# A change to a kernel

A Trainium2 kernel in Tile for eight cores. Each change is traced through the code before it is run; then its result is given, and at the end why.

## The inputs

From the reference program:

~~~python
kernel_name = 'mk_hybrid_d1_jaxref_r8_6378d1'
~~~

The reference program's inputs, by name, type and shape, before any split over the cores:

~~~text
L0_attn_a_x: bfloat16 [2, 1024, 512]
L0_attn_a_bv_q: bfloat16 [4, 128]
L0_attn_a_bv_k: bfloat16 [4, 128]
L0_attn_a_bv_v: bfloat16 [4, 128]
L0_attn_b_Wqkv: bfloat16 [512, 544]
L0_attn_b_Wo: bfloat16 [512, 512]
L0_ffn_weight: bfloat16 [512, 512]
L0_ffn_bias: bfloat16 [512]
L0_ffn_gate_w: bfloat16 [8, 512]
L0_ffn_in_channel_scale: bfloat16 [8, 512]
L0_ffn_out_channel_scale: bfloat16 [8, 512]
~~~

## The kernel

This version passes the check below. Parts that the changes do not touch are left out, as marked.

~~~python
import numpy as np
import ml_dtypes
import concourse.bass as bass
from concourse import mybir
BF = mybir.dt.bfloat16
F32 = mybir.dt.float32
I32 = mybir.dt.int32
AF = mybir.ActivationFunctionType
OP = mybir.AluOpType
AX = mybir.AxisListType
EPS = 1e-5
NEG = -1e30
QLIM2 = 225.0
KLIM2 = 16.0
GROUPS = [list(range(8))]
def input_shard_spec():
    return {"L0_attn_a_x": ("core_a", None, None)}
def _tables():
    bf = ml_dtypes.bfloat16
    own = np.zeros((8, 128, 800), np.float32)
    for pid in range(8):
        j = pid % 4
# ... lines 23 to 38 left out
    rr = np.zeros((128, 4, 32))
# ... lines 40 to 47 left out
    sm = np.zeros((128, 8, 128))
# ... lines 49 to 75 left out
def kernel(tc, ins, outs):
# ... lines 77 to 90 left out
    ) as pgen:
        pidg = nc.gpsimd.partition_id()
        own = sb.tile([128, 800], BF, name="own")
        nc.gpsimd.dma_start(out=own[:], in_=own_d[bass.ds(pidg, 1)].squeeze(0))
        pidv = nc.vector.partition_id()
        b4v = nc.vector.snap((pidv // 4) * 4)
        jv = nc.vector.snap(pidv % 4)
        pida = nc.scalar.partition_id()
        b4a = nc.scalar.snap((pida // 4) * 4)
        x = sb.tile([128, 8, 512], BF, name="x")
        com = sb.tile([128, 4356], BF, name="com")
        xr = x_in[0].rearrange("(n p) d -> p n d", p=128)
        nc.sync.dma_start(out=x[:, 0:1], in_=xr[:, 0:1])
        nc.scalar.dma_start(out=x[:, 1:2], in_=xr[:, 1:2])
        nc.sync.dma_start(out=x[:, 2:4], in_=xr[:, 2:4])
        nc.scalar.dma_start(out=com[:, 0:260], in_=com_d[:, 0:260])
        idf = sb.tile([128, 130], F32, name="idf")
        bvr = sb.tile([4, 3, 128], BF, name="bvr")
        for i, k in enumerate("qkv"):
            nc.sync.dma_start(out=bvr[:, i], in_=ins["L0_attn_a_bv_" + k][:, :])
        nc.scalar.dma_start(out=idf[:], in_=idf_d[:, :])
        gwr = sb.tile([8, 512], BF, name="gwr")
        nc.sync.dma_start(out=gwr[:], in_=ins["L0_ffn_gate_w"][:, :])
        nc.sync.dma_start(out=x[:, 4:6], in_=xr[:, 4:6])
        nc.sync.dma_start(out=x[:, 6:8], in_=xr[:, 6:8])
        wraw = sb.tile([128, 4, 512], BF, name="wraw")
        nc.sync.dma_start(out=wraw[:], in_=ins["L0_ffn_weight"][:, :].rearrange("(n p) d -> p n d", p=128))
        wqr = sb.tile([128, 4, 544], BF, name="wqr")
        nc.sync.dma_start(out=wqr[:], in_=ins["L0_attn_b_Wqkv"][:, :].rearrange("(n p) d -> p n d", p=128))
        bir = sb.tile([4, 128], BF, name="bir")
        nc.sync.dma_start(out=bir[:], in_=ins["L0_ffn_bias"][:].rearrange("(b p) -> b p", b=4))
        ics = sb.tile([8, 512], BF, name="ics")
        nc.sync.dma_start(out=ics[:], in_=ins["L0_ffn_in_channel_scale"][:, :])
        ocs = sb.tile([8, 512], BF, name="ocs")
        nc.sync.dma_start(out=ocs[:], in_=ins["L0_ffn_out_channel_scale"][:, :])
        nc.sync.dma_start(out=com[:, 260:4356], in_=com_d[:, 260:4356])
        wo = sb.tile([128, 4, 512], BF, name="wo")
        nc.sync.dma_start(out=wo[:], in_=ins["L0_attn_b_Wo"][:, :].rearrange("(n p) c -> p n c", p=128))
        bib = sb.tile([128, 512], BF, name="bib")
        nc.sync.dma_start(out=bib[:], in_=ins["L0_ffn_bias"][:].partition_broadcast(128))
        ident = com[:, 0:128]
        RM = com[:, 128:256].rearrange("p (a b) -> p a b", a=4)
        gsel = com[:, 256:260]
        KC = com[:, 260:1284].rearrange("p (k c) -> p k c", k=8)
        QC = com[:, 1284:3332].rearrange("p (f m q) -> p f m q", f=2, m=8)
        SELM = com[0:32, 3332:4356].rearrange("p (m c) -> p m c", m=8)
        SEL = own[:, 0:32]
        LB = own[:, 32:160]
        LA = own[:, 160:288]
        MASKN = own[:, 288:800]
        nhalf = sb.tile([128, 8], F32, name="nhalf")
        nc.gpsimd.memset(nhalf[:], -0.5)
        onesb = sb.tile([128, 128], BF, name="onesb")
        nc.vector.memset(onesb[:], 1.0)
        ones512 = sb.tile([128, 128], BF, name="ones512")
        nc.vector.memset(ones512[:], 1.0 / 512.0)
        onesf = sb.tile([128, 1], F32, name="onesf")
        nc.vector.memset(onesf[:], 1.0)
        wqp = sb.tile([128, 4, 32, 32], BF, name="wqp")
        wkv = sb.tile([128, 4, 4, 32], BF, name="wkv")
        kvc = sb.tile([128, 4, 32], BF, name="kvc")
        rmask = idf[:, 128:129]
        kmask = idf[:, 129:130]
        VA = sb.tile([128, 8, 32], BF, name="VA")
        nc.gpsimd.memset(VA[:], 1.0)
        wz = sb.tile([128, 512], BF, name="wz")
        nc.vector.memset(wz[:], 0.0)
        scratch = pav.tile([128, 512], F32, name="scratch", tag="av")
        def warm(n, src):
            for _ in range(n):
                nc.tensor.matmul(scratch[:], lhsT=wz[:, 0:128], rhs=src, start=True, stop=True)
        def gen(shape, dt=F32, name="g"):
            return pgen.tile(shape, dt, name=name, tag="gen")
        xn = sb.tile([128, 8, 512], BF, name="xn")
        kT = sb.tile([128, 4, 8, 128], BF, name="kT")
        qT = sb.tile([128, 4, 2, 128], BF, name="qT")
        xqT = sb.tile([128, 4, 2, 128], BF, name="xqT")
        ab = sb.tile([4, 3], F32, name="ab")
        bsg = sb.tile([4, 3, 128], F32, name="bsg")
        cT = sb.tile([128, 3, 4], F32, name="cT")
        tiny = sb.tile([4, 1], F32, name="tiny")
        nc.vector.memset(tiny[:], 1.2e-38)
        al4 = sb.tile([4, 3, 4], F32, name="al4")
        def binds():
            nc.scalar.activation(bsg[:], bvr[:], AF.Sign, bias=tiny[:])
            junk = sb.tile([4, 128], F32, name="junk")
            for i in range(3):
# ... lines 178 to 188 left out
        SC = 4.0 * 128 ** (-0.5) / 2.0
        def ln0(hf):
            st = []
            for t2 in range(0, 4, 2):
                bs = wk.tile([128, 2, 6], F32, name="bs")
                mv = wk.tile([128, 2, 2], F32, name="mv")
                for t in range(2):
                    nc.vector.bn_stats(bs[:, t], x[:, 4 * hf + t2 + t])
                for t in range(2):
                    nc.vector.bn_aggr(mv[:, t], bs[:, t])
                ve = wk.tile([128, 2], F32, name="ve0")
                nc.vector.tensor_scalar(ve[:], mv[:, :, 1], EPS, None, op0=OP.add)
                r = wk.tile([128, 2], F32, name="r0")
                nc.gpsimd.tensor_tensor(r[:], ve[:], nhalf[:, 0:2], op=OP.pow)
                st.append((mv, r))
                yield
            for t2 in range(0, 4, 2):
                mv, r = st[t2 // 2]
                kb = 4 * hf + t2
                nm = wk.tile([128, 2], F32, name="nm0")
                nc.vector.scalar_tensor_tensor(nm[:], mv[:, :, 0], -1.0, r[:], op0=OP.mult, op1=OP.mult)
                for t in range(2):
                    if hf == 0:
                        nc.vector.tensor_scalar(xn[:, kb + t], x[:, kb + t], r[:, t : t + 1], nm[:, t : t + 1], op0=OP.mult, op1=OP.add)
                    else:
                        nc.scalar.activation(xn[:, kb + t], x[:, kb + t], AF.Identity, scale=r[:, t : t + 1], bias=nm[:, t : t + 1])
                yield
                pk = psc.tile([128, 2, 4, 128], BF, name="pk", tag="sc")
                for t in range(2):
                    for h in range(4):
                        nc.tensor.transpose(pk[:, t, h], xn[:, kb + t, 128 * h : 128 * h + 128], ident)
                if hf == 0:
                    warm(2, xn[:, kb + 1])
                yield
                kv2 = kT[:, :, kb : kb + 2].rearrange("p h t c -> p t h c")
                if (t2 == 0) == (hf == 0):
                    nc.scalar.copy(kv2, pk[:])
                else:
                    nc.vector.tensor_copy(kv2, pk[:])
                yield
        def attnA(hf, res):
# ... lines 230 to 235 left out
            acc = pav.tile([128, 4, 128], F32, name="acc", tag="av")
            nkb = 4 * hf + 4
            first = [True]
            prev = None
            def sums(info, P):
                for z in range(2):
                    kb, q0, n = info[z]
                    for h in range(4):
                        vh = xn[:, kb, 128 * h : 128 * h + 128]
                        nc.tensor.matmul(acc[:, h, q0:128], lhsT=vh, rhs=onesb[:, 0:n], start=first[0], stop=False, skip_group_check=True)
                        first[0] = False
                        nc.tensor.matmul(acc[:, h, q0:128], lhsT=vh, rhs=P[:, z, h * n : h * n + n], start=False, stop=(kb == nkb - 1), skip_group_check=True)
            yield
            for kb2 in range(0, nkb, 2):
                ps = psc.tile([128, 2, 512], F32, name="psA", tag="sc")
                P = pp.tile([128, 2, 512], BF, name="PA", tag="P")
# ... lines 252 to 265 left out
                else:
                    for z in range(2):
                        w = 4 * info[z][2]
                        nc.scalar.activation(P[:, z, 0:w], ps[:, z, 0:w], AF.Tanh, scale=SC)
                if prev is not None:
                    sums(*prev)
                prev = (info, P)
                if kb2 == 0:
                    pr = gen([128, 4, 4, 32])
                    for t in range(4):
                        for h in range(4):
                            nc.tensor.matmul(pr[:, h, t], lhsT=x[:, 4 * hf + t, 128 * h : 128 * h + 128], rhs=SEL, start=(t == 0 and h == 0), stop=True, skip_group_check=True)
                    nc.scalar.copy(xqT[:, :, hf], pr[:].rearrange("p h t i -> p h (t i)"))
                yield
            sums(*prev)
            x1 = wk.tile([128, 4, 128], BF, name="x1")
            for h in range(4):
                nc.vector.scalar_tensor_tensor(x1[:, h], acc[:, h], cT[:, 2, h : h + 1], xqT[:, h, hf], op0=OP.mult, op1=OP.add)
            res.append(x1)
            yield
        wbT = sb.tile([128, 4, 512], BF, name="wbT")
        gw1 = sb.tile([128, 4, 8], BF, name="gw1")
        biT = sb.tile([128, 4], F32, name="biT")
        wm = sb.tile([128, 544], BF, name="wm")
        def prep_gate():
            gs = sb.tile([8, 1], F32, name="gs")
            gwc = sb.tile([8, 512], BF, name="gwc")
            nc.scalar.activation(gwc[:], gwr[:], AF.Copy, scale=-1.0 / 512.0, accum_out=gs[:])
            nc.scalar.activation(gwc[:], gwr[:], AF.Identity, bias=gs[:])
            yield
            pg = gen([128, 5, 8], BF)
            for b in range(4):
                nc.tensor.transpose(pg[:, b], gwc[:, 128 * b : 128 * b + 128], ident[0:8, 0:8])
            nc.tensor.transpose(pg[:, 4, 0:4], bir[:], ident[0:4, 0:4])
            nc.vector.tensor_copy(gw1[:], pg[:, 0:4])
            nc.vector.tensor_copy(biT[:], pg[:, 4, 0:4])
            yield
        def prep_w():
            for hb in range(4):
                pw = gen([128, 4, 128], BF)
                for ob in range(4):
                    nc.tensor.transpose(pw[:, ob], wraw[:, ob, 128 * hb : 128 * hb + 128], ident)
                nc.scalar.activation(wbT[:, hb], pw[:].rearrange("p a b -> p (a b)"), AF.Sign)
                if hb % 2 == 1:
                    yield
        def win(t, c0):
            return bass.AP(t.tensor, t.offset + c0, [list(t.ap[0]), [16, 16], [1, 32]])
        def prep_qkv():
            pm = gen([128, 512])
            pm2 = gen([128, 32])
# ... lines 316 to 324 left out
            yield
        def prep_win(eng, mh, b):
            eng.tensor_tensor(wqp[:, b, 16 * mh : 16 * mh + 16], win(wqr[:, b], 256 * mh), win(wm[:], 256 * mh), op=OP.subtract)
        def stats(xT, cols, n, wn):
            st = gen([128, 18], name="st")
            for b in range(4):
                nc.tensor.matmul(st[:, 0:1], lhsT=xT[:, b], rhs=ones512[:, 0:1], start=(b == 0), stop=(b == 3))
            for b in range(4):
                nc.tensor.matmul(st[:, 2 : 2 + n], lhsT=xT[:, b], rhs=cols(b), start=(b == 0), stop=(b == 3))
            sq = wk.tile([128, 4, 128], BF, name="sq")
            nc.vector.tensor_tensor(sq[:], xT[:], xT[:], op=OP.mult)
            for b in range(4):
                nc.tensor.matmul(st[:, 1:2], lhsT=sq[:, b], rhs=ones512[:, 0:1], start=(b == 0), stop=(b == 3))
            warm(wn, sq[:].rearrange("p a b -> p (a b)"))
            ss = wk.tile([128, 18], F32, name="ss")
            nc.vector.tensor_copy(ss[:, 0 : 2 + n], st[:, 0 : 2 + n])
            nv = wk.tile([128, 2], F32, name="nv")
            nc.vector.scalar_tensor_tensor(nv[:, 0:1], ss[:, 0:1], ss[:, 0:1], ss[:, 1:2], op0=OP.mult, op1=OP.subtract)
            nc.vector.tensor_scalar(nv[:, 1:2], nv[:, 0:1], -1.0, EPS, op0=OP.mult, op1=OP.add)
            r = wk.tile([128, 1], F32, name="r")
            nc.gpsimd.tensor_tensor(r[:], nv[:, 1:2], nhalf[:, 0:1], op=OP.pow)
            return ss, r
        def ffn(xT, natural, res, wn=0):
            pm = gen([128, 128], name="pm")
            for b in range(4):
                nc.tensor.matmul(pm[:], lhsT=ones512[:], rhs=xT[:, b], start=(b == 0), stop=(b == 3))
            pms = wk.tile([128, 128], F32, name="pms")
            nc.scalar.copy(pms[:], pm[:])
            ss, r = stats(xT, lambda b: gw1[:, b], 8, wn)
            yield
            mx = wk.tile([128, 1], F32, name="mx")
            nc.vector.reduce_max(mx[:], ss[:, 2:10], axis=AX.X)
            sd = wk.tile([128, 8], F32, name="sd")
            nc.vector.tensor_scalar(sd[:], ss[:, 2:10], mx[:], None, op0=OP.subtract)
            e = wk.tile([128, 8], F32, name="e")
            sm = wk.tile([128, 2], F32, name="sm")
            nc.scalar.activation(e[:], sd[:], AF.Exp, scale=r[:], accum_out=sm[:, 0:1])
            xc = wk.tile([128, 4, 128], BF, name="xc")
            nc.vector.tensor_tensor(xc[:], xT[:], pms[:].unsqueeze(1).to_broadcast([128, 4, 128]), op=OP.subtract)
            if natural:
# ... lines 365 to 367 left out
                xpb = wk.tile([128, 512], BF, name="xpb")
# ... lines 369 to 371 left out
            rt = wk.tile([128, 2, 8], BF, name="rt")
# ... lines 373 to 377 left out
            rT = wk.tile([8, 2, 128], BF, name="rT")
            nc.vector.tensor_copy(rT[:], prt[:])
            yield
            if not natural:
                xpb = wk.tile([128, 4, 128], BF, name="xpbT")
# ... lines 383 to 387 left out
            hT = wk.tile([128, 4, 128], BF, name="hT")
# ... lines 389 to 395 left out
            osc = wk.tile([128, 4, 128], F32, name="osc")
# ... lines 397 to 402 left out
            else:
                for ob in range(4):
                    for b in range(4):
                        nc.tensor.matmul(pmn[:, ob], lhsT=wbT[:, b, 128 * ob : 128 * ob + 128], rhs=hT[:, b], start=(b == 0), stop=(b == 3))
            t = wk.tile([128, 4, 128], BF, name="t")
            nc.vector.tensor_tensor(t[:], pmn[:], osc[:], op=OP.mult)
            x2 = wk.tile([128, 4, 128], BF, name="x2n" if natural else "x2")
            nc.vector.tensor_tensor(
                x2[:].rearrange("p a b -> p (a b)"),
                t[:].rearrange("p a b -> p (a b)"),
                xpb[:] if natural else xpb[:].rearrange("p a b -> p (a b)"),
                op=OP.add,
            )
            res.append(x2)
            yield
        QT = sb.tile([128, 2, 8, 128], BF, name="QT")
        KV = [sb.tile([128, 130], BF, name=f"KV{i}") for i in range(2)]
        EV = [sb.tile([128, 8, 130], BF, name=f"EV{i}") for i in range(2)]
        KU = sb.tile([128, 8, 128], BF, name="KU")
        VT = sb.tile([32, 8, 128], BF, name="VT")
        vv = sb.tile([128, 2, 2], F32, name="vv")
        flag = [sb.tile([1, 1], I32, name=f"flag{i}") for i in range(2)]
        kmax = [None, None]
        def qkv(hf, xT, wn=0):
            pkv = gen([128, 128], name="pkv")
            for b in range(4):
                nc.tensor.matmul(pkv[:], lhsT=wkv[:, b].rearrange("p g c -> p (g c)"), rhs=xT[:, b], start=(b == 0), stop=(b == 3))
            pks = wk.tile([128, 128], F32, name="pks")
            nc.scalar.copy(pks[:], pkv[:])
            ss, r = stats(xT, lambda b: kvc[:, b, 0:16], 16, wn)
            yield
            kn = wk.tile([128, 16], F32, name="kn")
            nc.vector.tensor_scalar(kn[:], ss[:, 2:18], r[:], 0.25, op0=OP.mult, op1=OP.mult)
            k2 = wk.tile([128, 16], F32, name="k2")
            nc.vector.tensor_tensor(k2[:], kn[:], kn[:], op=OP.mult)
            ks = wk.tile([128, 1], F32, name="ks")
            nc.vector.reduce_sum(ks[:], k2[:], axis=AX.X)
            nc.vector.tensor_copy(KV[hf][:, 128:130], ks[:].to_broadcast([128, 2]))
            prb = gen([128, 128], name="prb")
            nc.tensor.matmul(prb[:], lhsT=r[:].to_broadcast([128, 128]), rhs=idf[:, 0:128], start=True, stop=True)
            rb = wk.tile([128, 2, 128], F32, name="rb")
            nc.scalar.copy(rb[:, 0], prb[:])
            nc.scalar.activation(rb[:, 1], prb[:], AF.Copy, scale=rmask)
            nc.vector.tensor_tensor(KV[hf][:, 0:128], pks[:], rb[:, 0], op=OP.mult)
            with tc.collective(replica_groups=GROUPS, shared_outs=[EV[hf][:]], sems=1) as cc:
                (recv,) = cc.sems
                inc = cc.remote_dma_broadcast_einops(EV[hf][:], KV[hf][:], remote_sem=recv, repeat="R p f -> S p R f")
                cc.wait_inc(recv, inc, acquire=[EV[hf][:]])
            yield
            for mh in range(2):
                pq = gen([128, 4, 128], name="pq")
                for m in range(4):
                    for b in range(4):
                        h = 16 * mh + 4 * m
                        w = wqp[:, b, h : h + 4].rearrange("p g c -> p (g c)")
                        nc.tensor.matmul(pq[:, m], lhsT=w, rhs=xT[:, b], start=(b == 0), stop=(b == 3))
                ms = slice(4 * mh, 4 * mh + 4)
                nc.vector.tensor_tensor(QT[:, hf, ms], pq[:], rb[:, 1].unsqueeze(1).to_broadcast([128, 4, 128]), op=OP.mult)
                nc.vector.tensor_tensor(QT[:, hf, ms], QT[:, hf, ms], QC[:, hf, ms], op=OP.add)
                yield
            q2 = wk.tile([128, 8, 128], BF, name="q2")
            if hf == 0:
                nc.scalar.activation(q2[:], QT[:, hf], AF.Square)
            else:
                nc.gpsimd.tensor_tensor(q2[:], QT[:, hf], QT[:, hf], op=OP.mult)
            yield
            src = EV[hf][:, bass.ds(b4v, 4), 0:128].rearrange("p j (k i) -> p k j i", k=4)
            ks4 = slice(4 * hf, 4 * hf + 4)
            for k in range(4):
                nc.vector.scalar_tensor_tensor(
                    KU[:, 4 * hf + k].rearrange("p (j i) -> p j i", j=4), src[:, k], kmask, KC[:, 4 * hf + k].rearrange("p (j i) -> p j i", j=4),
                    op0=OP.mult, op1=OP.add,
                )
            km = wk.tile([128, 1], F32, name="km")
            nc.vector.reduce_max(km[:], EV[hf][:, :, 128:129], axis=AX.XY)
            if hf == 1:
                nc.vector.tensor_tensor(km[:], km[:], kmax[0][:], op=OP.max)
            kmax[hf] = km
            nc.vector.tensor_scalar(vv[:, hf, 1:2], km[:], KLIM2, None, op0=OP.is_gt)
            srcv = EV[hf][0:32, bass.ds(b4a, 4), 0:128].rearrange("p j (k i) -> p k j i", k=4)
            nc.scalar.copy(VT[:, ks4].rearrange("p k (j i) -> p k j i", j=4), srcv)
            yield
            pn = gen([128, 8, 4], name="pn")
            for m in range(8):
                nc.tensor.matmul(pn[:, m], lhsT=q2[:, m], rhs=gsel, start=(m == 0), stop=True, skip_group_check=True)
            qm = wk.tile([128, 1], F32, name="qm")
            nc.vector.reduce_max(qm[:], pn[:].rearrange("p a b -> p (a b)"), axis=AX.X)
            nc.vector.tensor_scalar(vv[:, hf, 0:1], qm[:], QLIM2, None, op0=OP.is_gt)
            pf = gen([1, 2], name="pf")
            nc.tensor.matmul(pf[:], lhsT=onesf[:], rhs=vv[:, hf], start=True, stop=True)
            fs = wk.tile([1, 1], F32, name="fs")
            nc.vector.reduce_sum(fs[:], pf[:], axis=AX.X)
            nc.vector.tensor_copy(flag[hf][:], fs[:])
            pv = gen([128, 4, 32], BF, name="pv")
            for k in range(4):
                nc.tensor.transpose(pv[:, k], VT[:, 4 * hf + k], ident[0:32, 0:32])
            nc.vector.tensor_copy(VA[:, ks4, 0:16], pv[:, :, 16:32])
            yield
        def guard(hf):
            fv = nc.values_load(flag[hf][0:1, 0:1], engines=[mybir.EngineType.PE, mybir.EngineType.DVE], min_val=0, max_val=256)
            with tc.If(fv > 0):
                mx = wk.tile([128, 32, 2], F32, name="mxn")
                for c in range(hf + 1):
                    for h in range(32):
                        m, g = h // 4, h % 4
                        rows = slice(32 * g, 32 * g + 32)
                        pt = psc.tile([128, 2, 512], F32, name="pt", tag="sc")
                        nc.tensor.matmul(
                            pt[:, 0], lhsT=QT[rows, hf, m], rhs=KU[rows, 4 * c : 4 * c + 4].rearrange("p k q -> p (k q)"), start=True, stop=True
                        )
                        if c == hf:
                            sm = wk.tile([128, 512], F32, name="smn")
                            nc.vector.tensor_tensor(sm[:], pt[:, 0], MASKN, op=OP.add)
                            nc.vector.reduce_max(mx[:, h, c : c + 1], sm[:], axis=AX.X)
                        else:
                            nc.vector.reduce_max(mx[:, h, c : c + 1], pt[:, 0], axis=AX.X)
                if hf == 1:
                    nc.vector.tensor_tensor(mx[:, :, 0], mx[:, :, 0], mx[:, :, 1], op=OP.max)
                nm = wk.tile([128, 32], BF, name="nmn")
                nc.vector.tensor_scalar(nm[:], mx[:, :, 0], -1.0, None, op0=OP.mult)
                ptn = gen([32, 128], BF, name="ptn")
                nc.tensor.transpose(ptn[:], nm[:], ident)
                nmT = wk.tile([32, 128], BF, name="nmT")
                nc.vector.tensor_copy(nmT[:], ptn[:])
                for mh in range(2):
                    pmx = gen([128, 4, 128], name="pmx")
                    for m in range(4):
                        nc.tensor.matmul(pmx[:, m], lhsT=SELM[:, 4 * mh + m], rhs=nmT[:], start=True, stop=True)
                    ms = slice(4 * mh, 4 * mh + 4)
                    nc.vector.tensor_tensor(QT[:, hf, ms], QT[:, hf, ms], pmx[:], op=OP.add)
        def attnB(hf, res):
            av = [pav.tile([128, 4, 128], F32, name=f"av{u}", tag="av") for u in range(2)]
            last_kb = 4 * hf + 3
            items = []
            for kb in range(4 * hf + 4):
                q0 = max(0, 32 * (kb - 4 * hf))
                items += [(kb, q0, m0, m1) for m0, m1 in ([(0, 4), (4, 8)] if q0 < 64 else [(0, 8)])]
            def scores(it):
                kb, q0, m0, m1 = it
                n = 128 - q0
                w = (m1 - m0) * n
                diag = kb >= 4 * hf
                Ps = []
                for gp in range(2):
                    ps = psc.tile([128, 2, 512], F32, name="psB", tag="sc")
                    for z in range(2):
                        rows = slice(64 * gp + 32 * z, 64 * gp + 32 * z + 32)
                        nc.tensor.matmul(
                            ps[:, z, 0:w].rearrange("p (m q) -> p m q", q=n), lhsT=KU[rows, kb], rhs=QT[rows, hf, m0:m1, q0:128], start=True, stop=not diag, skip_group_check=True
                        )
                    if diag:
                        for z in range(2):
                            rows = slice(64 * gp + 32 * z, 64 * gp + 32 * z + 32)
                            for ma in range(m0, m1, 4):
                                pv = ps[:, z, 0:w].rearrange("p (m q) -> p m q", q=n)[:, ma - m0 : ma - m0 + 4, 0:32]
                                nc.tensor.matmul(pv, lhsT=LB[rows], rhs=RM[rows], start=False, stop=True, skip_group_check=True)
                    P = pp.tile([128, 2, 512], BF, name="PB", tag="P")
                    nc.scalar.activation(P[:, :, 0:w], ps[:, :, 0:w], AF.Exp)
                    Ps.append(P)
                return Ps
            def values(it, Ps):
                kb, q0, m0, m1 = it
                n = 128 - q0
                for ma in range(m0, m1, 4):
                    for g in range(4):
                        nc.tensor.matmul(
                            av[ma // 4][32 * g : 32 * g + 32, :, q0:128],
                            lhsT=VA[:, kb],
                            rhs=Ps[g // 2][:, g % 2, (ma - m0) * n : (ma - m0 + 4) * n].rearrange("p (m q) -> p m q", q=n),
                            start=(kb == 0),
                            stop=(kb == last_kb),
                            skip_group_check=True,
                        )
            prev = None
            for it in items:
                Ps = scores(it)
                if prev is not None:
                    values(*prev)
                prev = (it, Ps)
                yield
            values(*prev)
            res.append(av)
            yield
        def post(av, x2, res):
            pT = gen([128, 8, 4, 32], BF, name="pT")
            for mh in range(2):
                ar = wk.tile([128, 4, 128], BF, name=f"ar{mh}")
                if mh == 0:
                    nc.vector.tensor_copy(ar[:], av[mh][:])
                else:
                    nc.scalar.copy(ar[:], av[mh][:])
                for m in range(4):
                    nc.tensor.transpose(pT[:, 4 * mh + m].rearrange("p a b -> p (a b)"), ar[:, m], ident)
            rec = wk.tile([128, 8, 4], F32, name="rec")
            nc.vector.reciprocal(rec[:], pT[:, :, :, 16])
            at = wk.tile([128, 8, 4, 16], BF, name="at")
            nc.vector.tensor_tensor(at[:], pT[:, :, :, 0:16], rec[:].unsqueeze(3).to_broadcast([128, 8, 4, 16]), op=OP.mult)
            pa = gen([128, 4, 128], BF, name="pa")
            for b in range(4):
                nc.tensor.transpose(pa[:, b], at[:, 2 * b : 2 * b + 2].rearrange("p a b c -> p (a b c)"), ident)
            aT = wk.tile([128, 4, 128], BF, name="aT")
            nc.vector.tensor_copy(aT[:], pa[:])
            yield
            px = gen([128, 4, 128], name="pxo")
            for ob in range(4):
                for b in range(4):
                    nc.tensor.matmul(px[:, ob], lhsT=wo[:, b, 128 * ob : 128 * ob + 128], rhs=aT[:, b], start=(b == 0), stop=(b == 3))
            x3 = wk.tile([128, 4, 128], BF, name="x3")
            nc.vector.tensor_tensor(x3[:], x2[:], px[:], op=OP.add)
            res.append(x3)
            yield
        EO = [sb.tile([128, 8, 512], BF, name=f"EO{i}") for i in range(2)]
        def ship(hf, xo):
            with tc.collective(replica_groups=GROUPS, shared_outs=[EO[hf][:]], sems=1) as cc:
                (recv,) = cc.sems
                inc = cc.remote_dma_broadcast_einops(EO[hf][:], xo[:].rearrange("p a b -> p (a b)"), remote_sem=recv, repeat="R p f -> S p R f")
                cc.wait_inc(recv, inc, acquire=[EO[hf][:]])
            o = outs[0][:, :, :].rearrange("b (h i j) d -> h i b (j d)", h=2, j=4)
            for b in range(2):
                (nc.sync if b == 0 else nc.scalar).dma_start(
                    out=o[hf, :, b], in_=EO[hf][:, 4 * b : 4 * b + 4].rearrange("p j d -> p (j d)")
                )
        def main():
            def go(g, n=1000):
                for _ in range(n):
                    if next(g, 0) == 0:
                        return
            R = {k: [] for k in ("x1a", "x1b", "x2a", "x2b", "ava", "avb", "x3a", "x3b", "x4a", "x4b")}
            warm(16, wz[:])
            l0, l1, bi, pg = ln0(0), ln0(1), binds(), prep_gate()
            pw, pq = prep_w(), prep_qkv()
            go(l0, 2)
            go(bi, 1)
            go(pg, 1)
            go(l0)
            go(bi)
            a0 = attnA(0, R["x1a"])
            go(a0, 1)
            go(pw)
            warm(3, kT[:, 0, 0:4].rearrange("p a b -> p (a b)"))
            go(a0, 1)
            go(l1, 1)
            go(a0, 1)
            go(l1, 1)
            go(a0)
            go(pg)
            f0 = ffn(R["x1a"][0], False, R["x2a"], 3)
            go(f0, 1)
            go(l1, 1)
            go(pq, 1)
            go(f0, 1)
            go(l1, 1)
            go(f0, 1)
            go(l1, 2)
            go(pq)
            go(f0, 1)
            go(l1, 1)
            for b in range(4):
                prep_win(nc.gpsimd, 0, b)
            go(f0)
            go(l1)
            for b in range(4):
                prep_win(nc.vector, 1, b)
            q0 = qkv(0, R["x2a"][0], 4)
            a1 = attnA(1, R["x1b"])
            go(q0, 1)
            go(a1, 1)
            go(q0, 3)
            go(a1, 1)
            go(q0, 1)
            go(a1, 1)
            go(q0, 1)
            go(a1, 1)
            go(q0)
            go(a1)
            guard(0)
            b0 = attnB(0, R["ava"])
            f1 = ffn(R["x1b"][0], False, R["x2b"])
            for _ in range(5):
                go(f1, 1)
                go(b0, 1)
            q1 = qkv(1, R["x2b"][0])
            for _ in range(8):
                go(q1, 1)
                go(b0, 1)
            go(b0)
            go(q1)
            p0 = post(R["ava"][0], R["x2a"][0], R["x3a"])
            go(p0, 1)
            guard(1)
            b1 = attnB(1, R["avb"])
            go(b1, 1)
            go(p0, 1)
            go(b1, 1)
            go(p0)
            go(b1, 1)
            f2 = ffn(R["x3a"][0], True, R["x4a"])
            for _ in range(5):
                go(f2, 1)
                go(b1, 1)
            ship(0, R["x4a"][0])
            go(b1)
            go(post(R["avb"][0], R["x2b"][0], R["x3b"]))
            go(ffn(R["x3b"][0], True, R["x4b"]))
            ship(1, R["x4b"][0])
        E = mybir.EngineType
        with tc.manual_schedule(engines={E.PE, E.DVE, E.Activation, E.Pool}):
            main()
~~~

## The check

Each version is built for the chip and then run in the instruction-level simulator with its race detector on. The run must end, and the outputs must be finite and agree with the reference within bounds. A version can fail by a data race, a semaphore race, a deadlock, NaN or inf, wrong values, a read of memory that it has not written, or a refusal by the build. The simulator fills memory that was never written with NaN and refuses most reads of bytes that still belong to an earlier tile. Tile gives a tile its slot at its first write; tiles of one tag take their slots in the order in which the code first writes them, while other ready work may be reordered; a deadlock over slots is found when the kernel is built.

## Change 1, to the kernel above

~~~diff
--- before.py
+++ after.py
@@ -107,7 +107,7 @@
         idf = sb.tile([128, 130], F32, name="idf")
         bvr = sb.tile([4, 3, 128], BF, name="bvr")
         for i, k in enumerate("qkv"):
-            nc.sync.dma_start(out=bvr[:, i], in_=ins["L0_attn_a_bv_" + k][:, :])
+            nc.scalar.dma_start(out=bvr[:, i], in_=ins["L0_attn_a_bv_" + k][:, :])
         nc.scalar.dma_start(out=idf[:], in_=idf_d[:, :])
         gwr = sb.tile([8, 512], BF, name="gwr")
         nc.sync.dma_start(out=gwr[:], in_=ins["L0_ffn_gate_w"][:, :])
@@ -156,9 +156,13 @@
         wz = sb.tile([128, 512], BF, name="wz")
         nc.vector.memset(wz[:], 0.0)
         scratch = pav.tile([128, 512], F32, name="scratch", tag="av")
+        early = [True]
         def warm(n, src):
+            if n == 0:
+                return
+            to = scratch if early[0] else gen([128, 512], name="wt")
             for _ in range(n):
-                nc.tensor.matmul(scratch[:], lhsT=wz[:, 0:128], rhs=src, start=True, stop=True)
+                nc.tensor.matmul(to[:], lhsT=wz[:, 0:128], rhs=src, start=True, stop=True)
         def gen(shape, dt=F32, name="g"):
             return pgen.tile(shape, dt, name=name, tag="gen")
         xn = sb.tile([128, 8, 512], BF, name="xn")
@@ -278,10 +282,9 @@
                     nc.scalar.copy(xqT[:, :, hf], pr[:].rearrange("p h t i -> p h (t i)"))
                 yield
             sums(*prev)
-            x1 = wk.tile([128, 4, 128], BF, name="x1")
+            x1 = res
             for h in range(4):
-                nc.vector.scalar_tensor_tensor(x1[:, h], acc[:, h], cT[:, 2, h : h + 1], xqT[:, h, hf], op0=OP.mult, op1=OP.add)
-            res.append(x1)
+                nc.vector.scalar_tensor_tensor(x1[:, h, hf], acc[:, h], cT[:, 2, h : h + 1], xqT[:, h, hf], op0=OP.mult, op1=OP.add)
             yield
         wbT = sb.tile([128, 4, 512], BF, name="wbT")
         gw1 = sb.tile([128, 4, 8], BF, name="gw1")
@@ -343,6 +346,85 @@
             nc.vector.tensor_scalar(nv[:, 1:2], nv[:, 0:1], -1.0, EPS, op0=OP.mult, op1=OP.add)
             r = wk.tile([128, 1], F32, name="r")
             nc.gpsimd.tensor_tensor(r[:], nv[:, 1:2], nhalf[:, 0:1], op=OP.pow)
+            return ss, r
+        def ffn1(x1, x2, wn):
+            f2 = lambda t: t.rearrange("p b f q -> p b (f q)")
+            pm = gen([128, 256], name="pm2")
+            for b in range(4):
+                nc.tensor.matmul(pm[:], lhsT=ones512[:], rhs=f2(x1[:])[:, b], start=(b == 0), stop=(b == 3))
+            pms = wk.tile([128, 256], BF, name="pms2")
+            nc.scalar.copy(pms[:], pm[:])
+            ss, r = stats2(x1, lambda b: gw1[:, b], 8, wn)
+            yield
+            mx = wk.tile([128, 2], F32, name="mx2")
+            nc.vector.reduce_max(mx[:], ss[:, :, 2:10], axis=AX.X)
+            sd = wk.tile([128, 2, 8], F32, name="sd2")
+            nc.vector.tensor_tensor(sd[:], ss[:, :, 2:10], mx[:].unsqueeze(2).to_broadcast([128, 2, 8]), op=OP.subtract)
+            e = wk.tile([128, 2, 8], F32, name="e2")
+            sm = wk.tile([128, 2], F32, name="sm2")
+            for f in range(2):
+                nc.scalar.activation(e[:, f], sd[:, f], AF.Exp, scale=r[:, f : f + 1], accum_out=sm[:, f : f + 1])
+            xc = wk.tile([128, 4, 256], BF, name="xc2")
+            nc.vector.tensor_tensor(xc[:], f2(x1[:]), pms[:].unsqueeze(1).to_broadcast([128, 4, 256]), op=OP.subtract)
+            yield
+            rc = wk.tile([128, 2], F32, name="rc2")
+            nc.vector.reciprocal(rc[:], sm[:])
+            rr = wk.tile([128, 2], F32, name="rr2")
+            nc.vector.tensor_tensor(rr[:], rc[:], r[:], op=OP.mult)
+            rt = wk.tile([128, 2, 2, 8], BF, name="rt2")
+            nc.vector.tensor_tensor(rt[:, 0], e[:], rc[:].unsqueeze(2).to_broadcast([128, 2, 8]), op=OP.mult)
+            nc.vector.tensor_tensor(rt[:, 1], e[:], rr[:].unsqueeze(2).to_broadcast([128, 2, 8]), op=OP.mult)
+            prt = gen([8, 2, 2, 128], BF, name="prt2")
+            for z in range(2):
+                for f in range(2):
+                    nc.tensor.transpose(prt[:, z, f], rt[:, z, f], ident)
+            rT = wk.tile([8, 2, 256], BF, name="rT2")
+            nc.vector.tensor_copy(rT[:], prt[:].rearrange("p z f q -> p z (f q)"))
+            yield
+            xpb = wk.tile([128, 4, 256], BF, name="xpb2")
+            for b in range(4):
+                nc.gpsimd.tensor_scalar(xpb[:, b], f2(x1[:])[:, b], 1.0, biT[:, b : b + 1], op0=OP.mult, op1=OP.add)
+            pi = psc.tile([128, 4, 256], F32, name="pi2", tag="sc")
+            for b in range(4):
+                nc.tensor.matmul(pi[:, b], lhsT=ics[:, 128 * b : 128 * b + 128], rhs=rT[:, 0], start=True, stop=True)
+            hT = wk.tile([128, 4, 256], BF, name="hT2")
+            for b in range(0, 4, 2):
+                nc.vector.tensor_tensor(hT[:, b : b + 2], xc[:, b : b + 2], pi[:, b : b + 2], op=OP.mult)
+            po = psc.tile([128, 4, 256], F32, name="po2", tag="sc")
+            for b in range(4):
+                nc.tensor.matmul(po[:, b], lhsT=ocs[:, 128 * b : 128 * b + 128], rhs=rT[:, 1], start=True, stop=True)
+            osc = wk.tile([128, 4, 256], F32, name="osc2")
+            nc.scalar.copy(osc[:], po[:])
+            yield
+            for o2 in range(0, 4, 2):
+                pmn = gen([128, 2, 256], name="pmn2")
+                for b in range(4):
+                    for ob in range(2):
+                        nc.tensor.matmul(pmn[:, ob], lhsT=wbT[:, b, 128 * (o2 + ob) : 128 * (o2 + ob) + 128], rhs=hT[:, b], start=(b == 0 and ob == 0), stop=(b == 3), skip_group_check=True)
+                t = wk.tile([128, 2, 256], BF, name="t2")
+                nc.vector.tensor_tensor(t[:], pmn[:], osc[:, o2 : o2 + 2], op=OP.mult)
+                nc.vector.tensor_tensor(f2(x2[:])[:, o2 : o2 + 2], t[:], xpb[:, o2 : o2 + 2], op=OP.add)
+                yield
+        def stats2(xT, cols, n, wn):
+            st = gen([128, 2, 18], name="st2")
+            for f in range(2):
+                for b in range(4):
+                    nc.tensor.matmul(st[:, f, 0:1], lhsT=xT[:, b, f], rhs=ones512[:, 0:1], start=(b == 0 and f == 0), stop=(b == 3), skip_group_check=True)
+                for b in range(4):
+                    nc.tensor.matmul(st[:, f, 2 : 2 + n], lhsT=xT[:, b, f], rhs=cols(b), start=False, stop=(b == 3), skip_group_check=True)
+            sq = wk.tile([128, 4, 2, 128], BF, name="sq2")
+            for f in range(2):
+                nc.vector.tensor_tensor(sq[:, :, f], xT[:, :, f], xT[:, :, f], op=OP.mult)
+                for b in range(4):
+                    nc.tensor.matmul(st[:, f, 1:2], lhsT=sq[:, b, f], rhs=ones512[:, 0:1], start=False, stop=(b == 3), skip_group_check=True)
+            warm(wn, sq[:, 0:2].rearrange("p a b c -> p (a b c)"))
+            ss = wk.tile([128, 2, 18], F32, name="ss2")
+            nc.vector.tensor_copy(ss[:, :, 0 : 2 + n], st[:, :, 0 : 2 + n])
+            nv = wk.tile([128, 2, 2], F32, name="nv2")
+            nc.vector.tensor_tensor(nv[:, 0], ss[:, :, 0], ss[:, :, 0], op=OP.mult)
+            nc.vector.scalar_tensor_tensor(nv[:, 1], ss[:, :, 1], EPS, nv[:, 0], op0=OP.add, op1=OP.subtract)
+            r = wk.tile([128, 2], F32, name="r2")
+            nc.gpsimd.tensor_tensor(r[:], nv[:, 1], nhalf[:, 0:2], op=OP.pow)
             return ss, r
         def ffn(xT, natural, res, wn=0):
             pm = gen([128, 128], name="pm")
@@ -416,87 +498,102 @@
             res.append(x2)
             yield
         QT = sb.tile([128, 2, 8, 128], BF, name="QT")
-        KV = [sb.tile([128, 130], BF, name=f"KV{i}") for i in range(2)]
-        EV = [sb.tile([128, 8, 130], BF, name=f"EV{i}") for i in range(2)]
+        KV = sb.tile([128, 258], BF, name="KV")
+        EV = sb.tile([128, 8, 258], BF, name="EV")
         KU = sb.tile([128, 8, 128], BF, name="KU")
         VT = sb.tile([32, 8, 128], BF, name="VT")
-        vv = sb.tile([128, 2, 2], F32, name="vv")
+        vv = sb.tile([128, 3], F32, name="vv")
         flag = [sb.tile([1, 1], I32, name=f"flag{i}") for i in range(2)]
-        kmax = [None, None]
-        def qkv(hf, xT, wn=0):
-            pkv = gen([128, 128], name="pkv")
-            for b in range(4):
-                nc.tensor.matmul(pkv[:], lhsT=wkv[:, b].rearrange("p g c -> p (g c)"), rhs=xT[:, b], start=(b == 0), stop=(b == 3))
-            pks = wk.tile([128, 128], F32, name="pks")
+        def qkv(x2, wn):
+            f2 = lambda t: t.rearrange("p b f q -> p b (f q)")
+            pkv = gen([128, 256], name="pkv")
+            for b in range(4):
+                nc.tensor.matmul(pkv[:], lhsT=wkv[:, b].rearrange("p g c -> p (g c)"), rhs=f2(x2[:])[:, b], start=(b == 0), stop=(b == 3))
+            pks = wk.tile([128, 256], F32, name="pks")
             nc.scalar.copy(pks[:], pkv[:])
-            ss, r = stats(xT, lambda b: kvc[:, b, 0:16], 16, wn)
-            yield
-            kn = wk.tile([128, 16], F32, name="kn")
-            nc.vector.tensor_scalar(kn[:], ss[:, 2:18], r[:], 0.25, op0=OP.mult, op1=OP.mult)
-            k2 = wk.tile([128, 16], F32, name="k2")
-            nc.vector.tensor_tensor(k2[:], kn[:], kn[:], op=OP.mult)
-            ks = wk.tile([128, 1], F32, name="ks")
-            nc.vector.reduce_sum(ks[:], k2[:], axis=AX.X)
-            nc.vector.tensor_copy(KV[hf][:, 128:130], ks[:].to_broadcast([128, 2]))
-            prb = gen([128, 128], name="prb")
-            nc.tensor.matmul(prb[:], lhsT=r[:].to_broadcast([128, 128]), rhs=idf[:, 0:128], start=True, stop=True)
-            rb = wk.tile([128, 2, 128], F32, name="rb")
+            ss, r = stats2(x2, lambda b: kvc[:, b, 0:16], 16, wn)
+            yield
+            pqs = []
+            for hf in range(1):
+                pq = psc.tile([128, 8, 128], F32, name="pq", tag="sc")
+                for m in range(8):
+                    for b in range(4):
+                        w = wqp[:, b, 4 * m : 4 * m + 4].rearrange("p g c -> p (g c)")
+                        nc.tensor.matmul(pq[:, m], lhsT=w, rhs=x2[:, b, hf], start=(b == 0), stop=(b == 3))
+                pqs.append(pq)
+                if hf == 0:
+                    prb = gen([128, 2, 128], name="prb")
+                    for f in range(2):
+                        nc.tensor.matmul(prb[:, f], lhsT=r[:, f : f + 1].to_broadcast([128, 128]), rhs=idf[:, 0:128], start=True, stop=True)
+            rb = wk.tile([128, 2, 2, 128], F32, name="rb")
             nc.scalar.copy(rb[:, 0], prb[:])
             nc.scalar.activation(rb[:, 1], prb[:], AF.Copy, scale=rmask)
-            nc.vector.tensor_tensor(KV[hf][:, 0:128], pks[:], rb[:, 0], op=OP.mult)
-            with tc.collective(replica_groups=GROUPS, shared_outs=[EV[hf][:]], sems=1) as cc:
+            kn = wk.tile([128, 2, 16], F32, name="kn")
+            nc.vector.scalar_tensor_tensor(kn[:], ss[:, :, 2:18], 0.25, r[:].unsqueeze(2).to_broadcast([128, 2, 16]), op0=OP.mult, op1=OP.mult)
+            k2 = wk.tile([128, 2, 16], F32, name="k2")
+            nc.vector.tensor_tensor(k2[:], kn[:], kn[:], op=OP.mult)
+            ks = wk.tile([128, 2], F32, name="ks")
+            nc.vector.reduce_sum(ks[:], k2[:], axis=AX.X)
+            nc.vector.tensor_copy(KV[:, 256:258], ks[:])
+            nc.vector.tensor_tensor(KV[:, 0:256], pks[:], rb[:, 0].rearrange("p f q -> p (f q)"), op=OP.mult)
+            with tc.collective(replica_groups=GROUPS, shared_outs=[EV[:]], sems=1) as cc:
                 (recv,) = cc.sems
-                inc = cc.remote_dma_broadcast_einops(EV[hf][:], KV[hf][:], remote_sem=recv, repeat="R p f -> S p R f")
-                cc.wait_inc(recv, inc, acquire=[EV[hf][:]])
-            yield
-            for mh in range(2):
-                pq = gen([128, 4, 128], name="pq")
-                for m in range(4):
-                    for b in range(4):
-                        h = 16 * mh + 4 * m
-                        w = wqp[:, b, h : h + 4].rearrange("p g c -> p (g c)")
-                        nc.tensor.matmul(pq[:, m], lhsT=w, rhs=xT[:, b], start=(b == 0), stop=(b == 3))
-                ms = slice(4 * mh, 4 * mh + 4)
-                nc.vector.tensor_tensor(QT[:, hf, ms], pq[:], rb[:, 1].unsqueeze(1).to_broadcast([128, 4, 128]), op=OP.mult)
-                nc.vector.tensor_tensor(QT[:, hf, ms], QT[:, hf, ms], QC[:, hf, ms], op=OP.add)
-                yield
-            q2 = wk.tile([128, 8, 128], BF, name="q2")
-            if hf == 0:
-                nc.scalar.activation(q2[:], QT[:, hf], AF.Square)
-            else:
-                nc.gpsimd.tensor_tensor(q2[:], QT[:, hf], QT[:, hf], op=OP.mult)
-            yield
-            src = EV[hf][:, bass.ds(b4v, 4), 0:128].rearrange("p j (k i) -> p k j i", k=4)
-            ks4 = slice(4 * hf, 4 * hf + 4)
-            for k in range(4):
+                inc = cc.remote_dma_broadcast_einops(EV[:], KV[:], remote_sem=recv, repeat="R p f -> S p R f")
+                cc.wait_inc(recv, inc, acquire=[EV[:]])
+            yield
+            def qt(hf):
+                q2 = wk.tile([128, 8, 128], BF, name="q2")
+                for mh in range(2):
+                    ms = slice(4 * mh, 4 * mh + 4)
+                    if hf == 0:
+                        pq = pqs[0][:, ms]
+                    else:
+                        pqt = gen([128, 4, 128], name="pqt")
+                        for m in range(4):
+                            for b in range(4):
+                                w = wqp[:, b, 16 * mh + 4 * m : 16 * mh + 4 * m + 4].rearrange("p g c -> p (g c)")
+                                nc.tensor.matmul(pqt[:, m], lhsT=w, rhs=x2[:, b, hf], start=(b == 0), stop=(b == 3))
+                        pq = pqt[:]
+                    nc.vector.tensor_tensor(QT[:, hf, ms], pq, rb[:, 1, hf].unsqueeze(1).to_broadcast([128, 4, 128]), op=OP.mult)
+                    nc.vector.tensor_tensor(QT[:, hf, ms], QT[:, hf, ms], QC[:, hf, ms], op=OP.add)
+                    if hf == 0:
+                        nc.scalar.activation(q2[:, ms], QT[:, hf, ms], AF.Square)
+                    else:
+                        nc.gpsimd.tensor_tensor(q2[:, ms], QT[:, hf, ms], QT[:, hf, ms], op=OP.mult)
+                return q2
+            def judge(hf, q2):
+                pn = gen([128, 8, 4], name="pn")
+                for m in range(8):
+                    nc.tensor.matmul(pn[:, m], lhsT=q2[:, m], rhs=gsel, start=(m == 0), stop=True, skip_group_check=True)
+                qm = wk.tile([128, 1], F32, name="qm")
+                nc.vector.reduce_max(qm[:], pn[:].rearrange("p a b -> p (a b)"), axis=AX.X)
+                nc.vector.tensor_scalar(vv[:, hf : hf + 1], qm[:], QLIM2, vv[:, 2:3], op0=OP.is_gt, op1=OP.add)
+                pf = gen([1, 1], name="pf")
+                nc.tensor.matmul(pf[:], lhsT=onesf[:], rhs=vv[:, hf : hf + 1], start=True, stop=True)
+                nc.vector.tensor_copy(flag[hf][:], pf[:])
+            qa = qt(0)
+            yield
+            src = EV[:, bass.ds(b4v, 4), 0:256].rearrange("p j (k i) -> p k j i", k=8)
+            for k in range(8):
                 nc.vector.scalar_tensor_tensor(
-                    KU[:, 4 * hf + k].rearrange("p (j i) -> p j i", j=4), src[:, k], kmask, KC[:, 4 * hf + k].rearrange("p (j i) -> p j i", j=4),
-                    op0=OP.mult, op1=OP.add,
+                    KU[:, k].rearrange("p (j i) -> p j i", j=4), src[:, k], kmask, KC[:, k].rearrange("p (j i) -> p j i", j=4), op0=OP.mult, op1=OP.add
                 )
-            km = wk.tile([128, 1], F32, name="km")
-            nc.vector.reduce_max(km[:], EV[hf][:, :, 128:129], axis=AX.XY)
-            if hf == 1:
-                nc.vector.tensor_tensor(km[:], km[:], kmax[0][:], op=OP.max)
-            kmax[hf] = km
-            nc.vector.tensor_scalar(vv[:, hf, 1:2], km[:], KLIM2, None, op0=OP.is_gt)
-            srcv = EV[hf][0:32, bass.ds(b4a, 4), 0:128].rearrange("p j (k i) -> p k j i", k=4)
-            nc.scalar.copy(VT[:, ks4].rearrange("p k (j i) -> p k j i", j=4), srcv)
-            yield
-            pn = gen([128, 8, 4], name="pn")
-            for m in range(8):
-                nc.tensor.matmul(pn[:, m], lhsT=q2[:, m], rhs=gsel, start=(m == 0), stop=True, skip_group_check=True)
-            qm = wk.tile([128, 1], F32, name="qm")
-            nc.vector.reduce_max(qm[:], pn[:].rearrange("p a b -> p (a b)"), axis=AX.X)
-            nc.vector.tensor_scalar(vv[:, hf, 0:1], qm[:], QLIM2, None, op0=OP.is_gt)
-            pf = gen([1, 2], name="pf")
-            nc.tensor.matmul(pf[:], lhsT=onesf[:], rhs=vv[:, hf], start=True, stop=True)
-            fs = wk.tile([1, 1], F32, name="fs")
-            nc.vector.reduce_sum(fs[:], pf[:], axis=AX.X)
-            nc.vector.tensor_copy(flag[hf][:], fs[:])
-            pv = gen([128, 4, 32], BF, name="pv")
-            for k in range(4):
-                nc.tensor.transpose(pv[:, k], VT[:, 4 * hf + k], ident[0:32, 0:32])
-            nc.vector.tensor_copy(VA[:, ks4, 0:16], pv[:, :, 16:32])
+                if k == 3:
+                    km = wk.tile([128, 1], F32, name="km")
+                    nc.vector.reduce_max(km[:], EV[:, :, 256:258], axis=AX.XY)
+                    nc.vector.tensor_scalar(vv[:, 2:3], km[:], KLIM2, None, op0=OP.is_gt)
+                    judge(0, qa)
+            srcv = EV[0:32, bass.ds(b4a, 4), 0:256].rearrange("p j (k i) -> p k j i", k=8)
+            for z in range(2):
+                nc.scalar.copy(VT[:, 4 * z : 4 * z + 4].rearrange("p k (j i) -> p k j i", j=4), srcv[:, 4 * z : 4 * z + 4])
+            yield
+            qb = qt(1)
+            pv = gen([128, 8, 32], BF, name="pv")
+            for k in range(8):
+                nc.tensor.transpose(pv[:, k], VT[:, k], ident[0:32, 0:32])
+            nc.vector.tensor_copy(VA[:, :, 0:16], pv[:, :, 16:32])
+            yield
+            judge(1, qb)
             yield
         def guard(hf):
             fv = nc.values_load(flag[hf][0:1, 0:1], engines=[mybir.EngineType.PE, mybir.EngineType.DVE], min_val=0, max_val=256)
@@ -608,7 +705,7 @@
                 for b in range(4):
                     nc.tensor.matmul(px[:, ob], lhsT=wo[:, b, 128 * ob : 128 * ob + 128], rhs=aT[:, b], start=(b == 0), stop=(b == 3))
             x3 = wk.tile([128, 4, 128], BF, name="x3")
-            nc.vector.tensor_tensor(x3[:], x2[:], px[:], op=OP.add)
+            nc.vector.tensor_tensor(x3[:], x2, px[:], op=OP.add)
             res.append(x3)
             yield
         EO = [sb.tile([128, 8, 512], BF, name=f"EO{i}") for i in range(2)]
@@ -627,68 +724,51 @@
                 for _ in range(n):
                     if next(g, 0) == 0:
                         return
-            R = {k: [] for k in ("x1a", "x1b", "x2a", "x2b", "ava", "avb", "x3a", "x3b", "x4a", "x4b")}
+            R = {k: [] for k in ("ava", "avb", "x3a", "x3b", "x4a", "x4b")}
+            x1 = sb.tile([128, 4, 2, 128], BF, name="x1")
+            x2 = sb.tile([128, 4, 2, 128], BF, name="x2")
             warm(16, wz[:])
             l0, l1, bi, pg = ln0(0), ln0(1), binds(), prep_gate()
             pw, pq = prep_w(), prep_qkv()
             go(l0, 2)
             go(bi, 1)
+            go(l0)
             go(pg, 1)
-            go(l0)
             go(bi)
-            a0 = attnA(0, R["x1a"])
+            a0 = attnA(0, x1)
             go(a0, 1)
-            go(pw)
             warm(3, kT[:, 0, 0:4].rearrange("p a b -> p (a b)"))
             go(a0, 1)
+            go(l1, 2)
+            go(a0, 1)
+            go(pg)
+            go(l1, 2)
+            go(a0)
+            go(pw, 1)
             go(l1, 1)
-            go(a0, 1)
             go(l1, 1)
-            go(a0)
-            go(pg)
-            f0 = ffn(R["x1a"][0], False, R["x2a"], 3)
-            go(f0, 1)
-            go(l1, 1)
-            go(pq, 1)
-            go(f0, 1)
-            go(l1, 1)
-            go(f0, 1)
-            go(l1, 2)
+            go(pw)
+            go(l1)
+            a1 = attnA(1, x1)
+            go(a1, 2)
             go(pq)
-            go(f0, 1)
-            go(l1, 1)
+            go(a1)
             for b in range(4):
                 prep_win(nc.gpsimd, 0, b)
-            go(f0)
-            go(l1)
             for b in range(4):
                 prep_win(nc.vector, 1, b)
-            q0 = qkv(0, R["x2a"][0], 4)
-            a1 = attnA(1, R["x1b"])
-            go(q0, 1)
-            go(a1, 1)
-            go(q0, 3)
-            go(a1, 1)
-            go(q0, 1)
-            go(a1, 1)
-            go(q0, 1)
-            go(a1, 1)
-            go(q0)
-            go(a1)
+            go(ffn1(x1, x2, 4))
+            q = qkv(x2, 4)
+            go(q, 4)
             guard(0)
+            early[0] = False
             b0 = attnB(0, R["ava"])
-            f1 = ffn(R["x1b"][0], False, R["x2b"])
-            for _ in range(5):
-                go(f1, 1)
-                go(b0, 1)
-            q1 = qkv(1, R["x2b"][0])
-            for _ in range(8):
-                go(q1, 1)
-                go(b0, 1)
+            go(b0, 1)
+            go(q, 1)
+            go(b0, 1)
+            go(q, 1)
             go(b0)
-            go(q1)
-            p0 = post(R["ava"][0], R["x2a"][0], R["x3a"])
-            go(p0, 1)
+            p0 = post(R["ava"][0], x2[:, :, 0], R["x3a"])
             guard(1)
             b1 = attnB(1, R["avb"])
             go(b1, 1)
@@ -702,8 +782,8 @@
                 go(b1, 1)
             ship(0, R["x4a"][0])
             go(b1)
-            go(post(R["avb"][0], R["x2b"][0], R["x3b"]))
-            go(ffn(R["x3b"][0], True, R["x4b"]))
+            go(post(R["avb"][0], x2[:, :, 1], R["x3b"]))
+            go(ffn(R["x3b"][0], True, R["x4b"], 4))
             ship(1, R["x4b"][0])
         E = mybir.EngineType
         with tc.manual_schedule(engines={E.PE, E.DVE, E.Activation, E.Pool}):
~~~

### Trace

1. The hunks, in order.
 - H1: the three `bvr` loads move from the sync queue to the scalar queue.
 - H2: `warm` returns at n=0 and writes `scratch` (tag av), or a new `wt` tile (tag gen) once `early[0]` is False.
 - H3: `attnA` writes `x1[:, h, hf]` of a shared tile [128,4,2,128].
 - H4: new `ffn1` and `stats2` handle both halves at once, with gen tiles `pm2`, `st2`, `prt2`, `pmn2` and sc tiles `pi2`, `po2`.
 - H5: `qkv` is merged: one `KV` [128,258], one `EV` [128,8,258], one collective, `vv` [128,3], sc tile `pq`, gen tiles `pkv`, `prb`, `pqt`, `pn`, `pf`, `pv`.
 - H6: `post` takes an AP for `x2`.
 - H7: `main` is reordered, and the last `ffn` gets wn=4.

2. H1. `bvr[:, i]` is still written for i=0..2, and `binds` reads it through `AF.Sign`. The Trainium skill's DMA page makes ACT an HWDGE issuer on the same 16 engines, so the move is legal. Tile supplies the semaphore before the read.

3. H2. Could `scratch` be written after its slot has passed to another av tile? The tag's first writes come in the order scratch, acc(0), acc(1), then av0 and av1 of b0. The early warms are those of `main`, `ln0(0)`, `ffn1(...,4)` and `qkv(x2, 4)`. The `qkv` warm runs in its first step, before `early[0] = False`, and b0's first `values` comes later still. The only later nonzero warm is the last `ffn`, which takes `wt`. The pool sizes are in left-out lines. With two av slots, acc(1) takes acc(0)'s slot after its `x1` read, and b0 takes the slots of scratch and acc(1). No late writer is left.

4. Can `wt` deadlock in gen? On PE the order is pm, st, the sq matmuls, then wt. `pm` is freed by `nc.scalar.copy(pms[:], pm[:])`, which needs only pm. With two slots, wt follows pm while st waits for its copy. The copy of `ss` needs only st. No cycle results.

5. H3. `x1[:, h, hf]` is [128,128] for h=0..3 and hf=0,1. Both `go(a0)` and `go(a1)` finish before `ffn1`, so all 2048 bytes per partition are written before `f2(x1[:])` reads them.

6. H4, `stats2` flags: does a single `start` corrupt any column? At f=0, b=0, `st[:, 0, 0:1]` has start True and clears the bank's bits. Columns 2..2+n of f=0 find clear bits at b=0 and overwrite, then add for b=1..3. For f=1, column 0 has start False and finds its bit clear. Column 1 of each f behaves likewise. All outputs span 128 partitions, so the per-quadrant bits of the Trainium skill's PSUM page do not mix groups. Reads of `ss[:, :, 0:2+n]` touch only written columns. The variance is E2+EPS−m², as before.

7. `pmn2` interleaves ob inside b. Only (0,0) starts; ob=1 at b=0 overwrites under clear bits; b=1..3 add. At 2×256×4 = 2048 bytes it is exactly one bank. `pi2` and `po2` are 4096 bytes, like `psA`; each 256-column matmul stands alone, so a second start in a bank clears only bits, not data.

8. `ffn1` shapes and engines. `prt2[:, z, f]` gets [128,8] transposed to [8,128]; `rT` is [8,2,256]; `rhs=rT[:, 0]` is [8,256]. The gpsimd op reads only `x1` and `biT` in SBUF. Each DVE op has one PSUM input at most. `pms2` in BF16 rounds only a mean subtracted before another bf16 rounding, and no accumulation is stored there. Parts of the old `ffn` are left out, so exact equality of form cannot be compared; softmax times ics, with r folded into the ocs side, is consistent with `rt` [128,2,8].

9. H5, layout. `pks` columns are f·128+q, and `rb[:, 0]` flattens alike. `EV[..., 0:256]` split with k=8 gives k=4f+kk, i=0..31, matching `KU[:, k]`: k=0 reads columns 0–31, k=4 reads 128–159, k=7 reads 224–255. `KV[:, 256:258]` receives the two sums, so all 258 columns are written before the broadcast. `km` reads columns 256:258 after `wait_inc(..., acquire=[EV[:]])`.

10. `pq` lifetime: it holds one sc slot from `qkv` step 2 to `qt(0)` in step 3, with no other sc tile between them. Each m group sits in one bank, four per bank, run to completion in turn. `prb` is 1 KiB. `rb[:, 1, hf]` broadcasts to [128,4,128]. The second half uses `pqt` in gen, each read before the next mh.

11. `vv`: is column 2 written before `judge(0)`? At k=3 the lines write `km`, then `vv[:, 2:3]`, then call `judge`. The flag is a sum over 128 of values up to 2, at most 256, which meets `max_val=256`. `judge(1)` reads the same column 2, and its `vv[:, 1:2]` is fresh.

12. `main`, VA: `go(q, 4)` ends after the VT copies. `go(b0, 1)` issues scores of item 0 only, since `prev` is None. `go(q, 1)` writes QT half 1 and `VA[:, :, 0:16]`. The second `go(b0, 1)` is the first to call `values`, so VA is ready. The next `go(q, 1)` runs `judge(1)`, which precedes `guard(1)`. The scores use only half 0 of QT.

13. `post` against b1 over the av tag: the first `go(b1, 1)` writes only sc tiles. `go(p0, 1)` then copies both av tiles of b0. Only the second `go(b1, 1)` writes b1's av, so the two slots are already releasable and PE does not wait behind itself.

14. Early reorder: `go(l0)` precedes `warm(3, kT...)`; `go(l1)` completes before a1; `pg`, `pw` and `pq` complete before `ffn1` or `prep_win` needs them. The first `go(l1, 2)` takes the two statistics yields, and the second leaves one `pk` in sc, with no further sc tile in `go(a0)`. Hidden parts of `binds` and `prep_qkv` are not judged.

15. H6. `x2[:, :, 0]` is [128,4,128] in SBUF with `px` as the single PSUM input. Shared x1 and x2 add 4 KiB and EV shrinks by 32 bytes; the wk total cannot be formed.

16. No step ends in a fault. The riskiest new access is the first `values` read of VA, issued with b0 already begun; it is closed by `nc.vector.tensor_copy(VA[:, :, 0:16], pv[:, :, 16:32])` in the `go(q, 1)` between. The forecast is a pass, with residual doubt about pool sizes in left-out lines.

Verdict before the run: it passes the check (chance of passing: 80 in 100).

### Result

The version passed the check.

## Why change 1 passed

A near version deadlocked:

~~~text
concourse.bass_interp.DeadlockException: Deadlock detected!
Tile pt_908 (needed by I-906, BassTileConditionalBlock from kernel.py::587) is waiting for a slot of tag 'sc' of pool 'psc' (bufs=2); only 1 of that tag's slots is held (by pq_811), but this control-flow block can't start until as many are free as its body uses.
If the tiles on a line above must be live at the same time, raise bufs= for their tag or give some of them another tag.
Core 0, ins I-1089, InstMatmult from kernel.py::634 deadlocked waiting for instruction I-1079, InstTensorTensor from kernel.py::616 to complete in instruction I-1089
[cut]
~~~

From that version to this one:

~~~diff
--- before.py
+++ after.py
@@ -157,7 +157,11 @@
         nc.vector.memset(wz[:], 0.0)
         scratch = pav.tile([128, 512], F32, name="scratch", tag="av")
+        early = [True]
         def warm(n, src):
+            if n == 0:
+                return
+            to = scratch if early[0] else gen([128, 512], name="wt")
             for _ in range(n):
-                nc.tensor.matmul(scratch[:], lhsT=wz[:, 0:128], rhs=src, start=True, stop=True)
+                nc.tensor.matmul(to[:], lhsT=wz[:, 0:128], rhs=src, start=True, stop=True)
         def gen(shape, dt=F32, name="g"):
             return pgen.tile(shape, dt, name=name, tag="gen")
@@ -511,5 +515,5 @@
             yield
             pqs = []
-            for hf in range(2):
+            for hf in range(1):
                 pq = psc.tile([128, 8, 128], F32, name="pq", tag="sc")
                 for m in range(8):
@@ -542,5 +546,14 @@
                 for mh in range(2):
                     ms = slice(4 * mh, 4 * mh + 4)
-                    nc.vector.tensor_tensor(QT[:, hf, ms], pqs[hf][:, ms], rb[:, 1, hf].unsqueeze(1).to_broadcast([128, 4, 128]), op=OP.mult)
+                    if hf == 0:
+                        pq = pqs[0][:, ms]
+                    else:
+                        pqt = gen([128, 4, 128], name="pqt")
+                        for m in range(4):
+                            for b in range(4):
+                                w = wqp[:, b, 16 * mh + 4 * m : 16 * mh + 4 * m + 4].rearrange("p g c -> p (g c)")
+                                nc.tensor.matmul(pqt[:, m], lhsT=w, rhs=x2[:, b, hf], start=(b == 0), stop=(b == 3))
+                        pq = pqt[:]
+                    nc.vector.tensor_tensor(QT[:, hf, ms], pq, rb[:, 1, hf].unsqueeze(1).to_broadcast([128, 4, 128]), op=OP.mult)
                     nc.vector.tensor_tensor(QT[:, hf, ms], QT[:, hf, ms], QC[:, hf, ms], op=OP.add)
                     if hf == 0:
@@ -749,4 +762,5 @@
             go(q, 4)
             guard(0)
+            early[0] = False
             b0 = attnB(0, R["ava"])
             go(b0, 1)
~~~

The easiest place to break was pool `psc`, tag `sc`, which the message gives as `bufs=2`. `guard(0)` opens a conditional block whose body first writes `pt` with tag `sc`, and by the message that block cannot start until as many slots are free as its body uses.

In the near version `for hf in range(2):` made two `pq` tiles. The second was read only by `pqs[hf][:, ms]` in `qt(1)`, which `main` issues after `go(q, 4)` and `guard(0)`. So the block waited with one slot held by `pq_811`, while the read that would release that slot stood behind the block in the DVE order. The message reports the pair: an `InstMatmult` waiting for an `InstTensorTensor`. Counted from `with tc.If(fv > 0):` at line 587, line 616 is the guard body's own last add into `QT` and line 634 is the first matmul of `scores` in `attnB`, so the score matmul waits for a write inside the block that cannot start.

This version has `for hf in range(1):`. Its only `pq` is read by `pq = pqs[0][:, ms]` inside `qt(0)`, in the third step of `q`, before `guard(0)`. Half 1 uses `pqt = gen([128, 4, 128], name="pqt")`, tag `gen`, first written after the guard and read at once. At `guard(0)` no `pq` still awaits a later read. The `early[0] = False` edit also differs but bears on tags `av` and `gen`, not on the tag the message names.

On a chip. No chip run of this version is shown, and a pass in the simulator leaves that open.

The trace in hindsight. Step 10 decided it in part: it follows `pq` from its write to `qt(0)` and puts the second half in gen. It never names `guard(0)`, whose block needs free sc slots, so the real risk was met only indirectly.

Step 16 misplaced the risk in "The riskiest new access is the first `values` read of VA": the near version broke on the `sc` slots at `guard(0)`.

Step 13's "the first `go(b1, 1)` writes only sc tiles" is false as worded: `scores` also writes the `PB` tiles of tag `P`. It writes no `av` tile, so the step's conclusion holds.

Steps 3 and 4 guessed pool sizes; the pass shows that the slots suffice, not how many there are.

To carry over. When a merge of halves moves work across a Tile conditional block, list each tile that the block's body does not itself use but whose tag it also uses, and check that its last access, read or write, is issued before the block, or that the tag still has as many slots free as the body uses.
